# Reworked last-chunk MLP tail: per-tile hand-offs between TensorE, ScalarE and VectorE on new semaphores

A Trainium2 kernel in raw Bass, reviewed for correctness before it was run.

## The reference

~~~python
import numpy as np
import jax
import jax.numpy as jnp
def _softmax(x, axis=-1):
    return jax.nn.softmax(x, axis=axis)
def _gelu(x):
    return jax.nn.gelu(x, approximate=True)
def _silu(x):
    return jax.nn.silu(x)
def _sigmoid(x):
    return jax.nn.sigmoid(x)
def _layernorm(x, axis=-1, eps=1e-05):
    m = jnp.mean(x, axis=axis, keepdims=True)
    v = jnp.var(x, axis=axis, keepdims=True)
    return (x - m) / jnp.sqrt(v + eps)
def _scatter_add(tgt, idx, src, axis=0):
    return tgt.at[idx].add(src)
def _segment_sum(src, seg, n):
    return jax.ops.segment_sum(src, seg, n)
kernel_name = 'mk_dlrm_tower_d1_rec_r8_cc7332'
def setup_inputs(seed: int=0):
    np.random.seed(seed)
    _w = jnp.asarray
    def _rec_inputs():
        import jax
        import jax.numpy as jnp
        _tk = jax.random.key(seed)
        dense_ctx = jax.random.normal(jax.random.fold_in(_tk, 190), (512, 16), jnp.float32)
        ids = jnp.stack([jax.random.randint(jax.random.fold_in(_tk, 200 + f), (512,), 0, v, jnp.int32) for f, v in enumerate([125000, 1000, 12500, 1000, 1250, 12500, 12500, 1000, 12500, 125000, 1250, 1250, 12500, 1250, 1000, 1000, 1250, 125000, 12500, 1000, 1000, 1250, 1250, 12500, 12500, 1250, 1000, 1000, 1000, 1000, 1250, 1000])], axis=1)
        tbl_0 = 0.05 * jax.random.normal(jax.random.fold_in(_tk, 500 + 0), (125000, 64), jnp.float32)
        tbl_1 = 0.05 * jax.random.normal(jax.random.fold_in(_tk, 500 + 1), (1000, 64), jnp.float32)
        tbl_2 = 0.05 * jax.random.normal(jax.random.fold_in(_tk, 500 + 2), (12500, 64), jnp.float32)
        tbl_3 = 0.05 * jax.random.normal(jax.random.fold_in(_tk, 500 + 3), (1000, 64), jnp.float32)
        tbl_4 = 0.05 * jax.random.normal(jax.random.fold_in(_tk, 500 + 4), (1250, 64), jnp.float32)
        tbl_5 = 0.05 * jax.random.normal(jax.random.fold_in(_tk, 500 + 5), (12500, 64), jnp.float32)
        tbl_6 = 0.05 * jax.random.normal(jax.random.fold_in(_tk, 500 + 6), (12500, 64), jnp.float32)
        tbl_7 = 0.05 * jax.random.normal(jax.random.fold_in(_tk, 500 + 7), (1000, 64), jnp.float32)
        tbl_8 = 0.05 * jax.random.normal(jax.random.fold_in(_tk, 500 + 8), (12500, 64), jnp.float32)
        tbl_9 = 0.05 * jax.random.normal(jax.random.fold_in(_tk, 500 + 9), (125000, 64), jnp.float32)
        tbl_10 = 0.05 * jax.random.normal(jax.random.fold_in(_tk, 500 + 10), (1250, 64), jnp.float32)
        tbl_11 = 0.05 * jax.random.normal(jax.random.fold_in(_tk, 500 + 11), (1250, 64), jnp.float32)
        tbl_12 = 0.05 * jax.random.normal(jax.random.fold_in(_tk, 500 + 12), (12500, 64), jnp.float32)
        tbl_13 = 0.05 * jax.random.normal(jax.random.fold_in(_tk, 500 + 13), (1250, 64), jnp.float32)
        tbl_14 = 0.05 * jax.random.normal(jax.random.fold_in(_tk, 500 + 14), (1000, 64), jnp.float32)
        tbl_15 = 0.05 * jax.random.normal(jax.random.fold_in(_tk, 500 + 15), (1000, 64), jnp.float32)
        tbl_16 = 0.05 * jax.random.normal(jax.random.fold_in(_tk, 500 + 16), (1250, 64), jnp.float32)
        tbl_17 = 0.05 * jax.random.normal(jax.random.fold_in(_tk, 500 + 17), (125000, 64), jnp.float32)
        tbl_18 = 0.05 * jax.random.normal(jax.random.fold_in(_tk, 500 + 18), (12500, 64), jnp.float32)
        tbl_19 = 0.05 * jax.random.normal(jax.random.fold_in(_tk, 500 + 19), (1000, 64), jnp.float32)
        tbl_20 = 0.05 * jax.random.normal(jax.random.fold_in(_tk, 500 + 20), (1000, 64), jnp.float32)
        tbl_21 = 0.05 * jax.random.normal(jax.random.fold_in(_tk, 500 + 21), (1250, 64), jnp.float32)
        tbl_22 = 0.05 * jax.random.normal(jax.random.fold_in(_tk, 500 + 22), (1250, 64), jnp.float32)
        tbl_23 = 0.05 * jax.random.normal(jax.random.fold_in(_tk, 500 + 23), (12500, 64), jnp.float32)
        tbl_24 = 0.05 * jax.random.normal(jax.random.fold_in(_tk, 500 + 24), (12500, 64), jnp.float32)
        tbl_25 = 0.05 * jax.random.normal(jax.random.fold_in(_tk, 500 + 25), (1250, 64), jnp.float32)
        tbl_26 = 0.05 * jax.random.normal(jax.random.fold_in(_tk, 500 + 26), (1000, 64), jnp.float32)
        tbl_27 = 0.05 * jax.random.normal(jax.random.fold_in(_tk, 500 + 27), (1000, 64), jnp.float32)
        tbl_28 = 0.05 * jax.random.normal(jax.random.fold_in(_tk, 500 + 28), (1000, 64), jnp.float32)
        tbl_29 = 0.05 * jax.random.normal(jax.random.fold_in(_tk, 500 + 29), (1000, 64), jnp.float32)
        tbl_30 = 0.05 * jax.random.normal(jax.random.fold_in(_tk, 500 + 30), (1250, 64), jnp.float32)
        tbl_31 = 0.05 * jax.random.normal(jax.random.fold_in(_tk, 500 + 31), (1000, 64), jnp.float32)
        _rk = jax.random.fold_in(_tk, 7)
        W_top1 = 0.0441942 * jax.random.normal(jax.random.fold_in(_tk, 801), (512, 512), jnp.float32)
        W_top2 = 0.0441942 * jax.random.normal(jax.random.fold_in(_tk, 802), (512, 256), jnp.float32)
        W_top3 = 0.0625 * jax.random.normal(jax.random.fold_in(_tk, 803), (256, 1), jnp.float32)
        b_top1 = jnp.zeros((512,), jnp.float32)
        b_top2 = jnp.zeros((256,), jnp.float32)
        return (dense_ctx, ids, tbl_0, tbl_1, tbl_2, tbl_3, tbl_4, tbl_5, tbl_6, tbl_7, tbl_8, tbl_9, tbl_10, tbl_11, tbl_12, tbl_13, tbl_14, tbl_15, tbl_16, tbl_17, tbl_18, tbl_19, tbl_20, tbl_21, tbl_22, tbl_23, tbl_24, tbl_25, tbl_26, tbl_27, tbl_28, tbl_29, tbl_30, tbl_31, W_top1, b_top1, W_top2, b_top2, W_top3)
    dense_ctx, ids, tbl_0, tbl_1, tbl_2, tbl_3, tbl_4, tbl_5, tbl_6, tbl_7, tbl_8, tbl_9, tbl_10, tbl_11, tbl_12, tbl_13, tbl_14, tbl_15, tbl_16, tbl_17, tbl_18, tbl_19, tbl_20, tbl_21, tbl_22, tbl_23, tbl_24, tbl_25, tbl_26, tbl_27, tbl_28, tbl_29, tbl_30, tbl_31, W_top1, b_top1, W_top2, b_top2, W_top3 = _rec_inputs()
    def _L0_rec_setup():
        import jax, jax.numpy as jnp
        import numpy as np
        FIELDS = 32
        EMBED = 64
        BATCH = 1024
        PAIR = FIELDS * (FIELDS - 1) // 2
        def _pair_ids(fields):
            pairs = np.array([(i, j) for i in range(fields - 1) for j in range(i + 1, fields)], dtype=np.int32)
            return (jnp.asarray(pairs[:, 0]), jnp.asarray(pairs[:, 1]))
        key = jax.random.key(seed)
        k1, k2 = jax.random.split(key)
        inputs = jax.random.normal(k1, (BATCH, FIELDS, EMBED), dtype=jnp.float32)
        w = 0.05 * jax.random.normal(k2, (PAIR, EMBED, EMBED), dtype=jnp.float32)
        return {'inputs': inputs, 'w': w}
    _L0_rec_all = _L0_rec_setup()
    _L0_rec_in = {k: v for k, v in _L0_rec_all.items() if k in ('w',)}
    del _L0_rec_all
    return {'dense_ctx': dense_ctx, 'ids': ids, 'tbl_0': tbl_0, 'tbl_1': tbl_1, 'tbl_2': tbl_2, 'tbl_3': tbl_3, 'tbl_4': tbl_4, 'tbl_5': tbl_5, 'tbl_6': tbl_6, 'tbl_7': tbl_7, 'tbl_8': tbl_8, 'tbl_9': tbl_9, 'tbl_10': tbl_10, 'tbl_11': tbl_11, 'tbl_12': tbl_12, 'tbl_13': tbl_13, 'tbl_14': tbl_14, 'tbl_15': tbl_15, 'tbl_16': tbl_16, 'tbl_17': tbl_17, 'tbl_18': tbl_18, 'tbl_19': tbl_19, 'tbl_20': tbl_20, 'tbl_21': tbl_21, 'tbl_22': tbl_22, 'tbl_23': tbl_23, 'tbl_24': tbl_24, 'tbl_25': tbl_25, 'tbl_26': tbl_26, 'tbl_27': tbl_27, 'tbl_28': tbl_28, 'tbl_29': tbl_29, 'tbl_30': tbl_30, 'tbl_31': tbl_31, 'W_top1': W_top1, 'b_top1': b_top1, 'W_top2': W_top2, 'b_top2': b_top2, 'W_top3': W_top3, 'L0_rec_w': _L0_rec_in['w']}
def reference(dense_ctx, ids, tbl_0, tbl_1, tbl_2, tbl_3, tbl_4, tbl_5, tbl_6, tbl_7, tbl_8, tbl_9, tbl_10, tbl_11, tbl_12, tbl_13, tbl_14, tbl_15, tbl_16, tbl_17, tbl_18, tbl_19, tbl_20, tbl_21, tbl_22, tbl_23, tbl_24, tbl_25, tbl_26, tbl_27, tbl_28, tbl_29, tbl_30, tbl_31, W_top1, b_top1, W_top2, b_top2, W_top3, L0_rec_w):
    import jax
    import jax.numpy as jnp
    def _L0_rec_ref(inputs, w):
        import jax, jax.numpy as jnp
        import numpy as np
        FIELDS = 32
        EMBED = 64
        BATCH = 1024
        PAIR = FIELDS * (FIELDS - 1) // 2
        def _pair_ids(fields):
            pairs = np.array([(i, j) for i in range(fields - 1) for j in range(i + 1, fields)], dtype=np.int32)
            return (jnp.asarray(pairs[:, 0]), jnp.asarray(pairs[:, 1]))
        ids_x, ids_y = _pair_ids(FIELDS)
        p = inputs[:, ids_x, :]
        q = inputs[:, ids_y, :]
        pw = jnp.einsum('bpi,pij->bpj', p, w)
        out = jnp.einsum('bpj,bpj->bp', pw, q)
        return out
    e = jnp.stack([tbl_0[ids[:, 0]], tbl_1[ids[:, 1]], tbl_2[ids[:, 2]], tbl_3[ids[:, 3]], tbl_4[ids[:, 4]], tbl_5[ids[:, 5]], tbl_6[ids[:, 6]], tbl_7[ids[:, 7]], tbl_8[ids[:, 8]], tbl_9[ids[:, 9]], tbl_10[ids[:, 10]], tbl_11[ids[:, 11]], tbl_12[ids[:, 12]], tbl_13[ids[:, 13]], tbl_14[ids[:, 14]], tbl_15[ids[:, 15]], tbl_16[ids[:, 16]], tbl_17[ids[:, 17]], tbl_18[ids[:, 18]], tbl_19[ids[:, 19]], tbl_20[ids[:, 20]], tbl_21[ids[:, 21]], tbl_22[ids[:, 22]], tbl_23[ids[:, 23]], tbl_24[ids[:, 24]], tbl_25[ids[:, 25]], tbl_26[ids[:, 26]], tbl_27[ids[:, 27]], tbl_28[ids[:, 28]], tbl_29[ids[:, 29]], tbl_30[ids[:, 30]], tbl_31[ids[:, 31]]], axis=1)
    z = _L0_rec_ref(e, L0_rec_w)
    z = z.reshape(z.shape[0], -1)
    h = jnp.concatenate([z, dense_ctx], axis=1)
    h = jnp.maximum(h @ W_top1 + b_top1, 0.0)
    h = jnp.maximum(h @ W_top2 + b_top2, 0.0)
    y = h @ W_top3
    return y
_drawn_inputs = setup_inputs
def setup_inputs(seed=0):
    import zlib
    import numpy as np
    out = dict(_drawn_inputs(seed))
    spreads = {'b_top1': (0.0, 0.1), 'b_top2': (0.0, 0.1)}
    factors = {'tbl_0': 6.385,
     'tbl_1': 6.276,
     'tbl_2': 6.088,
     'tbl_3': 6.251,
     'tbl_4': 4.962,
     'tbl_5': 6.122,
     'tbl_6': 5.944,
     'tbl_7': 5.289,
     'tbl_8': 5.962,
     'tbl_9': 5.735,
     'tbl_10': 6.242,
     'tbl_11': 5.129,
     'tbl_12': 5.207,
     'tbl_13': 5.271,
     'tbl_14': 5.662,
     'tbl_15': 5.547,
     'tbl_16': 5.424,
     'tbl_17': 6.175,
     'tbl_18': 5.146,
     'tbl_19': 5.368,
     'tbl_20': 5.792,
     'tbl_21': 5.583,
     'tbl_22': 5.76,
     'tbl_23': 6.19,
     'tbl_24': 6.027,
     'tbl_25': 5.515,
     'tbl_26': 5.587,
     'tbl_27': 6.062,
     'tbl_28': 5.813,
     'tbl_29': 5.884,
     'tbl_30': 5.893,
     'tbl_31': 5.97}
    for name, (base, spread) in spreads.items():
        noise = np.random.default_rng([zlib.crc32(name.encode()), seed]).standard_normal(out[name].shape)
        drawn = base * np.exp(spread * noise) if base else spread * noise
        out[name] = jnp.asarray(drawn.astype(out[name].dtype))
    for name, factor in factors.items():
        out[name] = (out[name] * factor).astype(out[name].dtype)
    return out
~~~

## The kernel before

This version passed the check below.

~~~python
from contextlib import ExitStack
import numpy as np
import concourse.bass as bass
from concourse import mybir
F32 = mybir.dt.float32
I32 = mybir.dt.int32
U32 = mybir.dt.uint32
ALU = mybir.AluOpType
ACT = mybir.ActivationFunctionType
AXIS = mybir.AxisListType
P = 128
FIELDS = 32
EMB = 64
BATCH = 512
BCH = BATCH // P
DENSE = 16
H1, H2 = 512, 256
N1, N2 = H1 // P, H2 // P
KP = FIELDS // 2
UNITS = []
for _j in range(KP // 4):
    UNITS += [("four", _k, 4 * _m) for _k in range(4 * _j, 4 * _j + 4) for _m in range(_j)]
    UNITS += [("a", 4 * _j + 3, 4 * _j), ("b", 4 * _j + 3, 4 * _j)]
NU = len(UNITS)
NS = BCH * NU
TURNED = [3, 4, 5, 8, 9, 10, 11, 12, 18, 19, 21, 22, 24, 27, 28, 29]
SUMMED = [u for u in range(NU) if u not in TURNED]
NT, NA = len(TURNED), len(SUMMED)
ZCH = 4
ZA = 2
Z_ORDER = [z for z in range(ZCH) if z >= ZA] + list(range(ZA))
assert NU == 32 and NT == 16 and all(UNITS[u][0] == "four" for u in TURNED)
assert ZCH * P == FIELDS * (FIELDS - 1) // 2 + DENSE
TURN_AT = [TURNED, [5, 6, 7, 8, 9, 14, 16, 17, 18, 19, 20, 21, 22, 23, 26, 29], [2, 6, 7, 8, 9, 10, 14, 16, 17, 22, 23, 24, 26, 27, 28, 30], [0, 5, 9, 10, 11, 13, 14, 15, 18, 19, 20, 22, 23, 24, 25, 26]]
ORDER = []
for _c in range(BCH):
    _b, _a = iter(TURNED), iter(SUMMED)
    ORDER += [next(_b) if _i in TURN_AT[_c] else next(_a) for _i in range(NU)]
STEP = {(_t // NU, _u): _t for _t, _u in enumerate(ORDER)}
ROWS = [[('act', 5), ('dve', 4), ('act', 11), ('dve', 8), ('act', 15), ('act', 15), ('act', 21), ('dve', 21), ('act', 23), ('act', 29), ('act', 32), ('dve', 29), ('dve', 31), ('act', 38), ('dve', 38), ('act', 38)],
        [('act', 41), ('dve', 39), ('act', 45), ('dve', 43), ('act', 50), ('dve', 49), ('dve', 52), ('act', 51), ('dve', 52), ('act', 54), ('act', 61), ('act', 62), ('act', 67), ('act', 71), ('act', 71), ('dve', 65)],
        [('dve', 71), ('act', 78), ('act', 83), ('act', 86), ('act', 86), ('act', 92), ('dve', 80), ('act', 98), ('dve', 88), ('dve', 91), ('dve', 91), ('dve', 91), ('pool', 31), ('pool', 31), ('act', 99), ('act', 100)],
        [('pool', None), ('dve', 104), ('act', 107), ('act', 110), ('pool', None), ('pool', None), ('act', 112), ('pool', None), ('act', 116), ('act', 120), ('pool', None), ('dve', 118), ('pool', None), ('dve', 122), ('act', 122), ('pool', None)]]
Z_LAST = 31
def step_a(a):
    return STEP[a // NA, SUMMED[a % NA]]
def step_b(b):
    return STEP[b // NT, TURNED[b % NT]]
def row_summer(b):
    return ROWS[b // NT][b % NT][0]
def rows_done(b, engine):
    return sum(row_summer(v) == engine for v in range(b + 1))
STREAMS_B = ((0, 3, 1, 0), (3, 0, 2, 3))
def slot_of(u, bank, slot):
    kind, k, m = UNITS[u]
    if kind == "four":
        return k, m + slot, False
    if kind == "a":
        return m + (slot + 3) % 4, m + slot, False
    x, y = STREAMS_B[bank][slot], bank + slot // 2 + slot % 2
    return m + x, m + y, x == y
def z_row(u, bank, slot, r):
    if u in TURNED:
        b = TURNED.index(u)
        return (ZA + b // 8) * P + b % 8 * 16 + 8 * bank + 2 * slot + r
    return slot % 2 * P + 32 * (2 * bank + slot // 2) + 2 * SUMMED.index(u) + r
UR = 3
PR = 9
RB = 10
EC = 2
WU = 4
W_AT_ONCE = 2
XN = [1, 4, 4, 4]
GROUPS = [(c, k, XN[c]) for c in range(BCH) for k in range(0, KP, XN[c])]
NG = len(GROUPS)
X_AT = [[-1, -1, -1, -1, -1, 1, 2, 4, 6, 8, 9, 12, 13, 14, 16, 23],
        [27, 33, 39, 46],
        [58, 60, 70, 74],
        [83, 91, 99, 105]]
MLP_AT = [(7, 11, 20, 23, 30), (14, 16, 22, 29, 31), (14, 18, 22, 25, 27)]
USERS = [(at, "x", g) for g, at in enumerate(at for of_chunk in X_AT for at in of_chunk)]
USERS += [((c + 1) * NU + at, what, c) for c in range(BCH - 1) for what, at in zip(("z", "l1a", "l1b", "l2", "l3"), MLP_AT[c])]
USERS += [((BCH - 1) * NU + Z_LAST, "z", BCH - 1)] + [(NS, what, BCH - 1) for what in ("l1a", "l2", "l3")]
USERS.sort(key=lambda v: (v[0], v[1] != "x", v[2]))
TURNS = {t: [v[1:] for v in USERS if v[0] == t] for t in range(-1, NS)}
PLACE = {v[1:]: i for i, v in enumerate(USERS)}
GROUP_OF = {(c, k + i): g for g, (c, k, n) in enumerate(GROUPS) for i in range(n)}
SUMS_AT = ((1, 4, 5, 9, 21, 29, 31), (1, 6, 8, 10, 17, 22), (2, 7, 11, 12, 27), (5, 9, 14, 27, 28, 31))
SUMS_LATE = 2
SUMS, _a = {}, 0
for _t in range(NS):
    if _t % NU in SUMS_AT[_t // NU]:
        SUMS[_t] = [a for a in range(_a, BCH * NA) if step_a(a) <= _t - SUMS_LATE and a // NA == _a // NA]
        _a += len(SUMS[_t])
SUMS[NS] = list(range(_a, BCH * NA))
Z_LATE = [2, 2, 1]
Z_OUT = [Z_LATE[c] + min(t for t in SUMS if (c + 1) * NA - 1 in SUMS[t]) for c in range(BCH - 1)]
def dlrm_tower(nc, tables, ids, w, dense, w1, b1, w2, b2, w3, ident, out):
    with ExitStack() as ctx:
        def sb(name, shape, dt=F32):
            return ctx.enter_context(nc.sbuf_tensor(name, shape, dt))
        def ps(name, shape):
            return ctx.enter_context(nc.psum_tensor(name, shape, F32))
        def sem(name):
            return ctx.enter_context(nc.semaphore(name))
        idx = sb("idx", [P, BCH, FIELDS], I32)
        identity = sb("identity", [P, P])
        emb = sb("emb", [P, EC, FIELDS, EMB])
        eT = sb("eT", [P, EC, KP, P])
        ws = sb("ws", [P, NU, 4, P])
        prod = sb("prod", [P, PR, 2, 4, P])
        turned = sb("turned", [P, RB, 2 * 4 * 2, EMB])
        zB = sb("zB", [P, 2, NT * 16])
        select = sb("select", [P, 64])
        zT = sb("zT", [P, ZCH, BATCH])
        w1s = sb("w1s", [P, ZCH, H1])
        w2s = sb("w2s", [P, N1, H2])
        w3s = sb("w3s", [P, N2])
        b1s = sb("b1s", [P, N1])
        b2s = sb("b2s", [P, N2])
        h1 = sb("h1", [P, N1, P])
        h2 = sb("h2", [P, N2, P])
        y = sb("y", [1, BATCH])
        pu = ps("pu", [P, UR, 2, 4, P])
        pt = ps("pt", [P, 4, P])
        pz = ps("pz", [P, ZA, P])
        s_idx = sem("idx_in")
        s_ident = sem("identity_in")
        s_emb = [sem(f"emb_in{i}") for i in range(BCH * KP)]
        s_w = [sem(f"w_in{i}") for i in range(NU // WU)]
        s_dense = sem("dense_in")
        s_mlp = sem("mlp_in")
        zeroed = sem("select_zeroed")
        selected = sem("select_ready")
        xt_ready = sem("transposed")
        zt_ready = sem("z_transposed")
        pt_read = sem("pt_read")
        rows_act = sem("rows_by_scalar")
        rows_dve = sem("rows_by_vector")
        halved = sem("halved_by_gpsimd")
        rows_pool = sem("rows_by_gpsimd")
        u_ready = sem("u_ready")
        mult_done = sem("mult_done")
        sum_done = sem("sum_done")
        z_out = sem("z_in_sbuf")
        h1_ready = sem("h1_ready")
        h1_dve = sem("h1_by_vector")
        h2_ready = sem("h2_ready")
        h2_dve = sem("h2_by_vector")
        y_ready = sem("y_ready")
        stored = sem("stored")
        block = ctx.enter_context(nc.Block())
        last = BCH - 1
        def cols(c):
            return slice(c * P, (c + 1) * P)
        def by_vector(c, n, of):
            return c == last and n >= of // 2
        def l1_out(c, n):
            if c < last or n == 0:
                return pt[:, n, :]
            return pu[:, (NS + 1) % UR, 0, 0, :] if n == 1 else pu[:, NS % UR, n - 2, 0, :]
        def l2_out(c, n):
            return pu[:, (NS + 1) % UR, 1, 0, :] if by_vector(c, n, N2) else pt[:, n, :]
        @block.sync
        def _(sp):
            sp.dma_start(idx[:], ids).then_inc(s_idx, 16)
            sp.dma_start(identity[:], ident).then_inc(s_ident, 16)
            for g in range(NU // WU):
                if g >= W_AT_ONCE:
                    sp.wait_ge(s_emb[2 * (g - W_AT_ONCE) + 1], 16 * 2)
                sp.dma_start(ws[:, g * WU:(g + 1) * WU, :, :].rearrange("p u s i -> p (u s i)"),
                             w[:, g * WU:(g + 1) * WU, :, :].rearrange("p u s i -> p (u s i)")).then_inc(s_w[g], 16)
            sp.wait_ge(s_emb[KP - 1], 16 * 2)
            sp.dma_start(zT[:, 0:ZA, :], dense).then_inc(s_dense, 16)
            sp.dma_start(w1s[:], w1).then_inc(s_mlp, 16)
            sp.dma_start(w2s[:], w2).then_inc(s_mlp, 16)
            sp.dma_start(w3s[:], w3).then_inc(s_mlp, 16)
            sp.dma_start(b1s[:], b1).then_inc(s_mlp, 16)
            sp.dma_start(b2s[:], b2).then_inc(s_mlp, 16)
            sp.wait_ge(pt_read, len(USERS))
            sp.dma_start(out, y[:]).then_inc(stored, 16)
            sp.wait_ge(stored, 16)
        @block.gpsimd
        def _(pool):
            def row_sums(b):
                pool.wait_ge(mult_done, step_b(b) + 1)
                if b >= 2 * NT:
                    pool.wait_ge(zt_ready, b // NT - 1)
                halves = rows_done(b - 1, "pool") * 5
                t = turned[:, b % RB, :, :]
                for i in range(5):
                    n = EMB >> i + 1
                    if i:
                        pool.wait_ge(halved, halves + i)
                    nc.gpsimd.tensor_tensor(t[:, :, 0:n], t[:, :, 0:n], t[:, :, n:2 * n], ALU.add).then_inc(halved, 1)
                pool.wait_ge(halved, halves + 5)
                z = zB[:, b // NT % 2, b % NT * 16:b % NT * 16 + 16]
                nc.gpsimd.tensor_tensor(z, t[:, :, 0], t[:, :, 1], ALU.add).then_inc(rows_pool, 1)
            pool.wait_ge(s_idx, 16)
            for c in range(BCH):
                for x in range(FIELDS):
                    if c:
                        pool.wait_ge(u_ready, (c - 1) * NU + x + 1)
                    if c >= EC and x == 0:
                        pool.wait_ge(mult_done, (c - EC + 1) * NU)
                    nc.gpsimd.indirect_dma_start(
                        out=emb[:, c % EC, x, :], out_offset=None, in_=tables[x],
                        in_offset=bass.IndirectOffsetOnAxis(ap=idx[:, c, x:x + 1].bitcast(U32), axis=0),
                    ).then_inc(s_emb[c * KP + x // 2], 16)
                    for b in range((c - 1) * NT, c * NT):
                        if c and ROWS[b // NT][b % NT] == ("pool", x):
                            row_sums(b)
            for b in range(last * NT, BCH * NT):
                if row_summer(b) == "pool":
                    row_sums(b)
        @block.scalar
        def _(act):
            def copy_x(g):
                c, k, n = GROUPS[g]
                act.wait_ge(xt_ready, g + 1)
                if c >= EC:
                    act.wait_ge(mult_done, (c - EC + 1) * NU)
                nc.scalar.copy(eT[:, c % EC, k:k + n, :], pt[:, 0:n, :]).then_inc(pt_read, 1)
            def row_sums(b, half):
                act.wait_ge(mult_done, step_b(b) + 1)
                if b >= 2 * NT:
                    act.wait_ge(zt_ready, b // NT - 1)
                for v in range(8 * half, 8 * half + 8):
                    t = turned[:, b % RB, v, :]
                    i = nc.scalar.activation(t, t, ACT.Copy, accum_out=zB[:, b // NT % 2, b % NT * 16 + v:b % NT * 16 + v + 1])
                if half:
                    i.then_inc(rows_act, 1)
            def copy_z(c):
                act.wait_ge(zt_ready, c + 1)
                nc.scalar.copy(zT[:, ZA:ZCH, cols(c)], pt[:, 0:ZCH - ZA, :]).then_inc(pt_read, 1)
            def layer1(c, half):
                act.wait_ge(h1_ready, 2 * c + half + 1)
                act.wait_ge(s_mlp, 16 * 5)
                if c:
                    act.wait_ge(h2_ready, c)
                for n in range(2 * half, 2 * half + 2):
                    i = nc.scalar.activation(h1[:, n, :], l1_out(c, n), ACT.Relu, bias=b1s[:, n:n + 1])
                i.then_inc(pt_read, 1)
            def layer2(c):
                act.wait_ge(h2_ready, c + 1)
                if c:
                    act.wait_ge(y_ready, c)
                for n in range(N2):
                    if not by_vector(c, n, N2):
                        i = nc.scalar.activation(h2[:, n, :], l2_out(c, n), ACT.Relu, bias=b2s[:, n:n + 1])
                i.then_inc(pt_read, 1)
            def layer3(c):
                act.wait_ge(y_ready, c + 1)
                nc.scalar.copy(y[:, cols(c)], pt[0:1, 0, :]).then_inc(pt_read, 1)
            def through_pt(what, v):
                if what == "x":
                    copy_x(v)
                elif what == "z":
                    copy_z(v)
                elif what == "l1a":
                    layer1(v, 0)
                elif what == "l1b":
                    layer1(v, 1)
                elif what == "l2":
                    layer2(v)
                else:
                    layer3(v)
            for t in range(-1, NS):
                for user in TURNS.get(t, ()):
                    through_pt(*user)
                for b in range(BCH * NT):
                    for half in range(2):
                        if row_summer(b) == "act" and t == min(ROWS[b // NT][b % NT][1], NS - NU + Z_LAST - 1):
                            row_sums(b, half)
            layer1(last, 0)
            layer2(last)
            layer3(last)
        @block.vector
        def _(dve):
            nc.vector.memset(select[:], 0.0).then_inc(zeroed, 1)
            dve.wait_ge(zeroed, 1)
            nc.vector.memset(select[0:EMB, 30:31], 1.0).then_inc(selected, 1)
            nc.vector.memset(select[EMB:P, 31:32], 1.0).then_inc(selected, 1)
            def multiply(t):
                c, i = t // NU, ORDER[t]
                kind, k, m = UNITS[i]
                u = pu[:, t % UR, :, :, :]
                dve.wait_ge(u_ready, t + 1)
                if i in TURNED:
                    b = c * NT + TURNED.index(i)
                    if b >= RB:
                        dve.wait_ge(rows_act, rows_done(b - RB, "act"))
                        dve.wait_ge(rows_dve, rows_done(b - RB, "dve"))
                        if rows_done(b - RB, "pool"):
                            dve.wait_ge(rows_pool, rows_done(b - RB, "pool"))
                    e = emb[:, c % EC:c % EC + 1, 2 * m:2 * m + 8, :].rearrange("p o f i -> p o (f i)").broadcast_to([P, 2, 4 * P])
                    nc.vector.tensor_tensor(turned[:, b % RB, :, :].rearrange("p (x f) i -> p x (f i)", x=2),
                                            u.rearrange("p x s i -> p x (s i)"), e, ALU.mult).then_inc(mult_done, 1)
                    return
                a = c * NA + SUMMED.index(i)
                p = prod[:, a % PR, :, :, :]
                dve.wait_ge(pt_read, PLACE["x", GROUP_OF[c, k]] + 1)
                if a >= PR:
                    dve.wait_ge(sum_done, a - PR + 1)
                if kind == "b":
                    e = eT[:, c % EC, m, :]
                    e = bass.AP(e.tensor, e.offset, [e.ap[0], [P, 2], [P, 2], [1, 2 * P]])
                    nc.vector.tensor_tensor(p.rearrange("p x (h s) b -> p x h (s b)", h=2),
                                            u.rearrange("p x (h s) b -> p x h (s b)", h=2), e, ALU.mult).then_inc(mult_done, 1)
                else:
                    e = eT[:, c % EC:c % EC + 1, m:m + 4, :].rearrange("p o s b -> p o (s b)").broadcast_to([P, 2, 4 * P])
                    nc.vector.tensor_tensor(p.rearrange("p x s b -> p x (s b)"), u.rearrange("p x s b -> p x (s b)"), e,
                                            ALU.mult).then_inc(mult_done, 1)
            def row_sums(b):
                dve.wait_ge(mult_done, step_b(b) + 1)
                if b >= 2 * NT:
                    dve.wait_ge(zt_ready, b // NT - 1)
                nc.vector.tensor_reduce(zB[:, b // NT % 2, b % NT * 16:b % NT * 16 + 16], turned[:, b % RB, :, :],
                                        axis=AXIS.X, op=ALU.add).then_inc(rows_dve, 1)
            def z_rows(c):
                dve.wait_ge(s_dense, 16)
                dve.wait_ge(sum_done, (c + 1) * NA)
                nc.vector.tensor_tensor(zT[:, 0:ZA, cols(c)], pz[:], zT[:, 0:ZA, cols(c)], ALU.add).then_inc(z_out, 1)
            for t in range(NS):
                multiply(t)
                for b in range(BCH * NT):
                    if ROWS[b // NT][b % NT] == ("dve", t):
                        row_sums(b)
                if t in Z_OUT:
                    z_rows(Z_OUT.index(t))
            z_rows(last)
            dve.wait_ge(h1_ready, 2 * BCH)
            for n in range(N1 // 2, N1):
                nc.vector.tensor_scalar(h1[:, n, :], l1_out(last, n), b1s[:, n:n + 1], 0.0, ALU.add,
                                        ALU.max).then_inc(h1_dve, 1)
            dve.wait_ge(h2_ready, BCH)
            for n in range(N2 // 2, N2):
                nc.vector.tensor_scalar(h2[:, n, :], l2_out(last, n), b2s[:, n:n + 1], 0.0, ALU.add,
                                        ALU.max).then_inc(h2_dve, 1)
        @block.tensor
        def _(pe):
            def pt_free(what, v):
                if PLACE[what, v]:
                    pe.wait_ge(pt_read, PLACE[what, v])
            def transpose_x(g):
                c, k, n = GROUPS[g]
                pt_free("x", g)
                for i in range(n):
                    pe.wait_ge(s_emb[c * KP + k + i], 16 * 2)
                    mm = nc.tensor.transpose(pt[:, i, :], emb[:, c % EC, 2 * (k + i):2 * (k + i) + 2, :].rearrange("p f e -> p (f e)"),
                                             identity[:])
                mm.then_inc(xt_ready, 1)
            def transpose_z(c):
                pt_free("z", c)
                pe.wait_ge(rows_act, rows_done(c * NT + NT - 1, "act"))
                pe.wait_ge(rows_dve, rows_done(c * NT + NT - 1, "dve"))
                if rows_done(c * NT + NT - 1, "pool"):
                    pe.wait_ge(rows_pool, rows_done(c * NT + NT - 1, "pool"))
                for i in range(ZCH - ZA):
                    mm = nc.tensor.transpose(pt[:, i, :], zB[:, c % 2, i * P:(i + 1) * P], identity[:])
                mm.then_inc(zt_ready, 1)
            def products(t):
                c, u = t // NU, ORDER[t]
                if c == 0:
                    pe.wait_ge(s_w[u // WU], 16)
                pe.wait_ge(pt_read, PLACE["x", GROUP_OF[c, UNITS[u][1]]] + 1)
                if t >= UR:
                    pe.wait_ge(mult_done, t - UR + 1)
                if u in TURNED:
                    for bank in range(2):
                        rows = slice(EMB * bank, EMB * (bank + 1))
                        i = nc.tensor.matmul(pu[:, t % UR, bank, :, :], eT[rows, c % EC, UNITS[u][1], :], ws[rows, u, :, :],
                                             start=True, stop=True)
                    i.then_inc(u_ready, 1)
                    return
                for slot in range(4):
                    for bank in range(2):
                        k = slot_of(u, bank, slot)[0]
                        rows = slice(EMB * bank, EMB * (bank + 1))
                        i = nc.tensor.matmul(pu[:, t % UR, bank, slot, :], ws[rows, u, slot, :], eT[rows, c % EC, k, :],
                                             start=True, stop=True)
                i.then_inc(u_ready, 1)
            def sums(a):
                c, i = divmod(a, NA)
                pe.wait_ge(mult_done, step_a(a) + 1)
                if i == 0 and c:
                    pe.wait_ge(z_out, c)
                for turn in range(2):
                    for bank in range(2):
                        g = 2 * bank + turn
                        mm = nc.tensor.matmul(pz[32 * g:32 * g + 32, :, :], select[:, 30 - 2 * i:62 - 2 * i],
                                              prod[:, a % PR, bank, 2 * turn:2 * turn + 2, :], start=(i == 0), stop=(i == NA - 1))
                mm.then_inc(sum_done, 1)
            def layer1(c, ns, zs):
                for n in ns:
                    for z in zs:
                        i = nc.tensor.matmul(l1_out(c, n), w1s[:, z, n * P:(n + 1) * P], zT[:, z, cols(c)],
                                             start=(z == Z_ORDER[0]), stop=(z == Z_ORDER[-1]))
                    if z == Z_ORDER[-1] and n % 2:
                        i.then_inc(h1_ready, 1)
            def layer2(c):
                for n in range(N2):
                    for i in range(N1):
                        if by_vector(c, i, N1):
                            pe.wait_ge(h1_dve, i - 1)
                        else:
                            pe.wait_ge(pt_read, PLACE["l1a" if i < 2 else "l1b", c] + 1)
                        mm = nc.tensor.matmul(l2_out(c, n), w2s[:, i, n * P:(n + 1) * P], h1[:, i, :],
                                              start=(i == 0), stop=(i == N1 - 1))
                mm.then_inc(h2_ready, 1)
            def layer3(c):
                for i in range(N2):
                    if by_vector(c, i, N2):
                        pe.wait_ge(h2_dve, i)
                    else:
                        pe.wait_ge(pt_read, PLACE["l2", c] + 1)
                    mm = nc.tensor.matmul(pt[0:1, 0, :], w3s[:, i:i + 1], h2[:, i, :], start=(i == 0), stop=(i == N2 - 1))
                mm.then_inc(y_ready, 1)
            def through_pt(what, v):
                if what == "x":
                    transpose_x(v)
                elif what == "z":
                    transpose_z(v)
                elif what == "l1a":
                    pt_free("l1a", v)
                    pe.wait_ge(s_mlp, 16 * 5)
                    pe.wait_ge(z_out, v + 1)
                    layer1(v, (0, 1), Z_ORDER)
                elif what == "l1b":
                    pt_free("l1b", v)
                    layer1(v, (2, 3), Z_ORDER)
                elif what == "l2":
                    pt_free("l2", v)
                    layer2(v)
                else:
                    pt_free("l3", v)
                    layer3(v)
            pe.wait_ge(s_ident, 16)
            pe.wait_ge(selected, 2)
            for user in TURNS[-1]:
                through_pt(*user)
            for t in range(NS):
                products(t)
                for user in TURNS[t]:
                    through_pt(*user)
                for a in SUMS.get(t, ()):
                    sums(a)
            pt_free("l1a", last)
            pe.wait_ge(mult_done, NS - 1)
            layer1(last, (0, 2, 3, 1), Z_ORDER[:ZCH - ZA])
            for a in SUMS[NS]:
                sums(a)
            pe.wait_ge(z_out, BCH)
            layer1(last, range(N1), Z_ORDER[ZCH - ZA:])
            through_pt("l2", last)
            through_pt("l3", last)
def kernel(**inputs):
    import concourse.bacc as bacc
    from concourse.bass_utils import run_bass_kernel_spmd
    w = np.asarray(inputs["L0_rec_w"])
    pair = {}
    for i in range(FIELDS - 1):
        for j in range(i + 1, FIELDS):
            pair[i, j] = len(pair)
    w_blocks = np.zeros((2, EMB, NU, 4, 2, EMB), np.float32)
    rows = np.zeros(ZCH * P, np.int64)
    dense_rows = []
    for u in range(NU):
        for slot in range(4):
            for bank in range(2):
                k, m, same = slot_of(u, bank, slot)
                for r in range(2):
                    row = z_row(u, bank, slot, r)
                    if same and r == bank:
                        rows[row] = len(pair) + len(dense_rows)
                        dense_rows.append(row)
                        continue
                    x, y = 2 * k + bank, 2 * m + r
                    block = w[pair[min(x, y), max(x, y)]]
                    w_blocks[bank, :, u, slot, r, :] = block if x < y else block.T
                    rows[row] = pair[min(x, y), max(x, y)]
    w1 = np.asarray(inputs["W_top1"])[rows].reshape(ZCH, P, H1).transpose(1, 0, 2)
    dense = np.zeros((ZA * P, BATCH), np.float32)
    dense[dense_rows] = np.asarray(inputs["dense_ctx"]).T
    dense = dense.reshape(ZA, P, BATCH).transpose(1, 0, 2)
    arrays = {
        "ids": np.asarray(inputs["ids"]).reshape(BCH, P, FIELDS).transpose(1, 0, 2),
        "w": w_blocks.reshape(P, NU, 4, P),
        "dense": dense,
        "w1": w1,
        "b1": np.asarray(inputs["b_top1"]).reshape(N1, P).T,
        "w2": np.asarray(inputs["W_top2"]).reshape(N1, P, H2).transpose(1, 0, 2),
        "b2": np.asarray(inputs["b_top2"]).reshape(N2, P).T,
        "w3": np.asarray(inputs["W_top3"]).reshape(N2, P).T,
        "ident": np.eye(P, dtype=np.float32),
    }
    for f in range(FIELDS):
        arrays[f"tbl_{f}"] = np.asarray(inputs[f"tbl_{f}"])
    arrays = {f"in_{k}": np.ascontiguousarray(v) for k, v in arrays.items()}
    nc = bacc.Bacc("TRN2", target_bir_lowering=False, num_devices=1)
    aps = {k[3:]: nc.dram_tensor(k, v.shape, mybir.dt.from_np(v.dtype), kind="ExternalInput").ap()
           for k, v in arrays.items()}
    out = nc.dram_tensor("out_y", (BATCH, 1), F32, kind="ExternalOutput").ap()
    dlrm_tower(nc, [aps[f"tbl_{f}"] for f in range(FIELDS)], aps["ids"], aps["w"], aps["dense"],
               aps["w1"], aps["b1"], aps["w2"], aps["b2"], aps["w3"], aps["ident"],
               out.rearrange("b o -> o b"))
    r = run_bass_kernel_spmd(nc, [arrays], core_ids=[0])
    return r.results[0]["out_y"]
~~~

## The change

The change shortens the serial tail of the last batch chunk, where layers 1, 2 and 3 run with nothing left to overlap. Each layer-1 output tile is announced as soon as it is complete, in the order `L1_LAST = (0, 2, 1, 3)`, so ScalarE takes tiles 0 and 1 while VectorE takes tiles 2 and 3. Layer 2 then consumes `h1` tiles as they arrive, accumulating both outputs side by side, and layer 3 takes each half of `h2` as it becomes ready. The tail leaves the shared `pt_read` sequence and uses its own semaphores, and the early half of layer 1 starts after fewer multiplies.

~~~diff
--- before.py
+++ after.py
@@ -79,9 +79,9 @@
         [83, 91, 99, 105]]
 MLP_AT = [(7, 11, 20, 23, 30), (14, 16, 22, 29, 31), (14, 18, 22, 25, 27)]
 USERS = [(at, "x", g) for g, at in enumerate(at for of_chunk in X_AT for at in of_chunk)]
 USERS += [((c + 1) * NU + at, what, c) for c in range(BCH - 1) for what, at in zip(("z", "l1a", "l1b", "l2", "l3"), MLP_AT[c])]
-USERS += [((BCH - 1) * NU + Z_LAST, "z", BCH - 1)] + [(NS, what, BCH - 1) for what in ("l1a", "l2", "l3")]
+USERS += [((BCH - 1) * NU + Z_LAST, "z", BCH - 1)]
 USERS.sort(key=lambda v: (v[0], v[1] != "x", v[2]))
 TURNS = {t: [v[1:] for v in USERS if v[0] == t] for t in range(-1, NS)}
 PLACE = {v[1:]: i for i, v in enumerate(USERS)}
 GROUP_OF = {(c, k + i): g for g, (c, k, n) in enumerate(GROUPS) for i in range(n)}
@@ -143,25 +143,29 @@
         mult_done = sem("mult_done")
         sum_done = sem("sum_done")
         z_out = sem("z_in_sbuf")
         h1_ready = sem("h1_ready")
+        h1_last = sem("h1_of_last_chunk")
+        h1_act = sem("h1_by_scalar")
         h1_dve = sem("h1_by_vector")
         h2_ready = sem("h2_ready")
+        h2_last = sem("h2_of_last_chunk")
+        h2_act = sem("h2_by_scalar")
         h2_dve = sem("h2_by_vector")
         y_ready = sem("y_ready")
+        y_last = sem("y_of_last_chunk")
         stored = sem("stored")
         block = ctx.enter_context(nc.Block())
         last = BCH - 1
         def cols(c):
             return slice(c * P, (c + 1) * P)
-        def by_vector(c, n, of):
-            return c == last and n >= of // 2
+        L1_LAST = (0, 2, 1, 3)
         def l1_out(c, n):
             if c < last or n == 0:
                 return pt[:, n, :]
             return pu[:, (NS + 1) % UR, 0, 0, :] if n == 1 else pu[:, NS % UR, n - 2, 0, :]
         def l2_out(c, n):
-            return pu[:, (NS + 1) % UR, 1, 0, :] if by_vector(c, n, N2) else pt[:, n, :]
+            return pu[:, (NS + 1) % UR, 1, 0, :] if c == last and n == 1 else pt[:, n, :]
         @block.sync
         def _(sp):
             sp.dma_start(idx[:], ids).then_inc(s_idx, 16)
             sp.dma_start(identity[:], ident).then_inc(s_ident, 16)
@@ -176,9 +180,9 @@
             sp.dma_start(w2s[:], w2).then_inc(s_mlp, 16)
             sp.dma_start(w3s[:], w3).then_inc(s_mlp, 16)
             sp.dma_start(b1s[:], b1).then_inc(s_mlp, 16)
             sp.dma_start(b2s[:], b2).then_inc(s_mlp, 16)
-            sp.wait_ge(pt_read, len(USERS))
+            sp.wait_ge(y_last, 1)
             sp.dma_start(out, y[:]).then_inc(stored, 16)
             sp.wait_ge(stored, 16)
         @block.gpsimd
         def _(pool):
@@ -245,10 +249,9 @@
                 act.wait_ge(h2_ready, c + 1)
                 if c:
                     act.wait_ge(y_ready, c)
                 for n in range(N2):
-                    if not by_vector(c, n, N2):
-                        i = nc.scalar.activation(h2[:, n, :], l2_out(c, n), ACT.Relu, bias=b2s[:, n:n + 1])
+                    i = nc.scalar.activation(h2[:, n, :], l2_out(c, n), ACT.Relu, bias=b2s[:, n:n + 1])
                 i.then_inc(pt_read, 1)
             def layer3(c):
                 act.wait_ge(y_ready, c + 1)
                 nc.scalar.copy(y[:, cols(c)], pt[0:1, 0, :]).then_inc(pt_read, 1)
@@ -271,11 +274,17 @@
                 for b in range(BCH * NT):
                     for half in range(2):
                         if row_summer(b) == "act" and t == min(ROWS[b // NT][b % NT][1], NS - NU + Z_LAST - 1):
                             row_sums(b, half)
-            layer1(last, 0)
-            layer2(last)
-            layer3(last)
+            act.wait_ge(h2_ready, last)
+            for n in range(N1 // 2):
+                act.wait_ge(h1_last, L1_LAST.index(n) + 1)
+                nc.scalar.activation(h1[:, n, :], l1_out(last, n), ACT.Relu, bias=b1s[:, n:n + 1]).then_inc(h1_act, 1)
+            act.wait_ge(y_ready, last)
+            act.wait_ge(h2_last, 1)
+            nc.scalar.activation(h2[:, 0, :], l2_out(last, 0), ACT.Relu, bias=b2s[:, 0:1]).then_inc(h2_act, 1)
+            act.wait_ge(y_ready, BCH)
+            nc.scalar.copy(y[:, cols(last)], pt[0:1, 0, :]).then_inc(y_last, 1)
         @block.vector
         def _(dve):
             nc.vector.memset(select[:], 0.0).then_inc(zeroed, 1)
             dve.wait_ge(zeroed, 1)
@@ -328,16 +337,14 @@
                         row_sums(b)
                 if t in Z_OUT:
                     z_rows(Z_OUT.index(t))
             z_rows(last)
-            dve.wait_ge(h1_ready, 2 * BCH)
             for n in range(N1 // 2, N1):
+                dve.wait_ge(h1_last, L1_LAST.index(n) + 1)
                 nc.vector.tensor_scalar(h1[:, n, :], l1_out(last, n), b1s[:, n:n + 1], 0.0, ALU.add,
                                         ALU.max).then_inc(h1_dve, 1)
-            dve.wait_ge(h2_ready, BCH)
-            for n in range(N2 // 2, N2):
-                nc.vector.tensor_scalar(h2[:, n, :], l2_out(last, n), b2s[:, n:n + 1], 0.0, ALU.add,
-                                        ALU.max).then_inc(h2_dve, 1)
+            dve.wait_ge(h2_last, 2)
+            nc.vector.tensor_scalar(h2[:, 1, :], l2_out(last, 1), b2s[:, 1:2], 0.0, ALU.add, ALU.max).then_inc(h2_dve, 1)
         @block.tensor
         def _(pe):
             def pt_free(what, v):
                 if PLACE[what, v]:
@@ -390,31 +397,23 @@
                         g = 2 * bank + turn
                         mm = nc.tensor.matmul(pz[32 * g:32 * g + 32, :, :], select[:, 30 - 2 * i:62 - 2 * i],
                                               prod[:, a % PR, bank, 2 * turn:2 * turn + 2, :], start=(i == 0), stop=(i == NA - 1))
                 mm.then_inc(sum_done, 1)
-            def layer1(c, ns, zs):
-                for n in ns:
-                    for z in zs:
-                        i = nc.tensor.matmul(l1_out(c, n), w1s[:, z, n * P:(n + 1) * P], zT[:, z, cols(c)],
-                                             start=(z == Z_ORDER[0]), stop=(z == Z_ORDER[-1]))
-                    if z == Z_ORDER[-1] and n % 2:
-                        i.then_inc(h1_ready, 1)
+            def layer1(c, n, zs):
+                for z in zs:
+                    i = nc.tensor.matmul(l1_out(c, n), w1s[:, z, n * P:(n + 1) * P], zT[:, z, cols(c)],
+                                         start=(z == Z_ORDER[0]), stop=(z == Z_ORDER[-1]))
+                return i
             def layer2(c):
                 for n in range(N2):
                     for i in range(N1):
-                        if by_vector(c, i, N1):
-                            pe.wait_ge(h1_dve, i - 1)
-                        else:
-                            pe.wait_ge(pt_read, PLACE["l1a" if i < 2 else "l1b", c] + 1)
+                        pe.wait_ge(pt_read, PLACE["l1a" if i < 2 else "l1b", c] + 1)
                         mm = nc.tensor.matmul(l2_out(c, n), w2s[:, i, n * P:(n + 1) * P], h1[:, i, :],
                                               start=(i == 0), stop=(i == N1 - 1))
                 mm.then_inc(h2_ready, 1)
             def layer3(c):
+                pe.wait_ge(pt_read, PLACE["l2", c] + 1)
                 for i in range(N2):
-                    if by_vector(c, i, N2):
-                        pe.wait_ge(h2_dve, i)
-                    else:
-                        pe.wait_ge(pt_read, PLACE["l2", c] + 1)
                     mm = nc.tensor.matmul(pt[0:1, 0, :], w3s[:, i:i + 1], h2[:, i, :], start=(i == 0), stop=(i == N2 - 1))
                 mm.then_inc(y_ready, 1)
             def through_pt(what, v):
                 if what == "x":
@@ -424,12 +423,14 @@
                 elif what == "l1a":
                     pt_free("l1a", v)
                     pe.wait_ge(s_mlp, 16 * 5)
                     pe.wait_ge(z_out, v + 1)
-                    layer1(v, (0, 1), Z_ORDER)
+                    layer1(v, 0, Z_ORDER)
+                    layer1(v, 1, Z_ORDER).then_inc(h1_ready, 1)
                 elif what == "l1b":
                     pt_free("l1b", v)
-                    layer1(v, (2, 3), Z_ORDER)
+                    layer1(v, 2, Z_ORDER)
+                    layer1(v, 3, Z_ORDER).then_inc(h1_ready, 1)
                 elif what == "l2":
                     pt_free("l2", v)
                     layer2(v)
                 else:
@@ -444,17 +445,34 @@
                 for user in TURNS[t]:
                     through_pt(*user)
                 for a in SUMS.get(t, ()):
                     sums(a)
-            pt_free("l1a", last)
+            pe.wait_ge(pt_read, len(USERS))
+            layer1(last, 0, Z_ORDER[:ZCH - ZA])
+            pe.wait_ge(mult_done, NS - 2)
+            for n in (2, 3):
+                layer1(last, n, Z_ORDER[:ZCH - ZA])
             pe.wait_ge(mult_done, NS - 1)
-            layer1(last, (0, 2, 3, 1), Z_ORDER[:ZCH - ZA])
+            layer1(last, 1, Z_ORDER[:ZCH - ZA])
             for a in SUMS[NS]:
                 sums(a)
             pe.wait_ge(z_out, BCH)
-            layer1(last, range(N1), Z_ORDER[ZCH - ZA:])
-            through_pt("l2", last)
-            through_pt("l3", last)
+            for n in L1_LAST:
+                layer1(last, n, Z_ORDER[ZCH - ZA:]).then_inc(h1_last, 1)
+            for i in L1_LAST:
+                if i < N1 // 2:
+                    pe.wait_ge(h1_act, i + 1)
+                else:
+                    pe.wait_ge(h1_dve, i - N1 // 2 + 1)
+                for n in range(N2):
+                    mm = nc.tensor.matmul(l2_out(last, n), w2s[:, i, n * P:(n + 1) * P], h1[:, i, :],
+                                          start=(i == L1_LAST[0]), stop=(i == L1_LAST[-1]))
+                    if i == L1_LAST[-1]:
+                        mm.then_inc(h2_last, 1)
+            pe.wait_ge(h2_act, 1)
+            nc.tensor.matmul(pt[0:1, 0, :], w3s[:, 0:1], h2[:, 0, :], start=True, stop=False)
+            pe.wait_ge(h2_dve, 1)
+            nc.tensor.matmul(pt[0:1, 0, :], w3s[:, 1:2], h2[:, 1, :], start=False, stop=True).then_inc(y_ready, 1)
 def kernel(**inputs):
     import concourse.bacc as bacc
     from concourse.bass_utils import run_bass_kernel_spmd
     w = np.asarray(inputs["L0_rec_w"])
~~~

## The check

The check is the build for the chip, then a run in the instruction-level simulator with its race detector on. The run must end, and the outputs must be finite and agree with the reference within bounds. The ways it can end:

A. it passes
B. a data race: two accesses to the same memory (SBUF, PSUM or DRAM) that nothing orders, a PSUM bank conflict among them
C. a semaphore race: a wait that different increments can meet, or an increment or clear that is not ordered with a wait and can change what the wait sees
D. deadlock or hang: instructions wait on each other for ever, whether the build finds the cycle, the simulator stops, or the run times out
E. NaN or inf turns up in an output or on the way
F. wrong values: finite, but they differ from the reference by more than the check allows
G. a read of memory that was never written or still holds another tile's data, or an access out of bounds
H. the build refuses the kernel: no space, an operand or instruction that the hardware rules do not allow, or a check of the builder such as low-precision accumulation
I. the chip stops the program with an error

## The review, before the run

**Turn list.** `USERS` loses the three entries at `NS`, which sorted last, so every other `PLACE` is unchanged. All remaining users lie in `TURNS[-1..127]`, and ScalarE increments `pt_read` once for each. `pe.wait_ge(pt_read, len(USERS))` therefore asks for the number that the old `pt_free("l1a", last)` asked for. It covers `copy_z(3)`, so both `pt` and `zT[:, 2:4, cols(last)]` are settled.

**PSUM placement.** `NS % UR` is 2 and `(NS + 1) % UR` is 0.
- Layer-1 tile 0 is in `pt`, tile 1 in `pu[0]` bank 0, and tiles 2 and 3 in `pu[2]` banks 0 and 1.
- Layer-2 output 0 is in `pt`, and output 1 in `pu[0]` bank 1.
- Each `[4, P]` fp32 block is one 2 KiB bank, so the four layer-1 groups that stay open through `SUMS[NS]` cannot clear each other's bits. `pz` is a separate tensor.

**Early reuse of `pu`, the place that deserves the least trust.** Slot 2 was last used by t=125, and its multiply brings `mult_done` to 126. `pe.wait_ge(mult_done, NS - 2)` is exactly 126. Slot 0 was last used by t=126, which needs 127, and `NS - 1` gives it before tile 1 is written. That wait also covers `pu[0]` bank 1 for layer 2. VectorE may still be reading slot 1 for t=127, but nothing in the tail touches slot 1.

**`h1_last`.** TensorE alone increments it: tile 0 gives 1, tile 2 gives 2, tile 1 gives 3, tile 3 gives 4. ScalarE waits for 1 and 3, VectorE for 2 and 4, by `L1_LAST.index(n) + 1`. Each reader drains a bank that TensorE has left.

**`h1_act` and `h1_dve`.** Layer 2 visits tiles 0, 2, 1, 3 and waits for act 1, dve 1, act 2, dve 2. These match the producers' order. The first layer-2 matmul overwrites `pt`, and `h1_act >= 1` proves ScalarE has finished reading layer-1 tile 0 there. While ScalarE reads `pu[0]` bank 0, TensorE writes only `pt`, `pu[0]` bank 1 and `pu[2]` bank 1.

**`h2_last`, `h2_act` and `h2_dve`.** At tile 3, output 0 gives 1 and output 1 gives 2. ScalarE takes `pt` after 1, and VectorE takes `pu[0]` bank 1 after 2. Layer 3 overwrites `pt` only after `h2_act >= 1`, and it reads `h2[:, 1, :]` only after `h2_dve >= 1`.

**Reuse of `h1` and `h2`.** ScalarE waits for `h2_ready >= 3` and `y_ready >= 3`, both met by chunk 2. VectorE has no such wait of its own. However, `h1_last` and `h2_last` come from TensorE instructions issued after chunk 2's layers 2 and 3, and those had waited for the older ScalarE writes.

**Biases.** VectorE never waits on `s_mlp`, as before. The order comes through TensorE, which waited for `16 * 5` in chunk 0.

**Output store.** `y_last` is raised by the last ScalarE instruction, so the three earlier `y` slices are complete. The kernel already relies on in-order completion in `row_sums`, where one increment stands for sixteen activations.

**Chunks 0 to 2.** `layer1(v, 1, ...)` and `layer1(v, 3, ...)` each raise `h1_ready`, two per chunk, which matches `2 * c + half + 1`. No use of `by_vector` remains, and all `PLACE` lookups for layers 1 to 3 are for c < 3.

**Deadlock.** The chain is `copy_z`, partial layer 1, remaining sums, `z_rows(last)`, rest of layer 1, ScalarE and VectorE, layer 2, both again, layer 3, then copy and store. No engine waits for something behind its own wait. `y_ready` reaches 4, which is the value ScalarE asks for.

**Semaphores and numerics.** About 100 semaphores are named, against the 256 per core that the Trainium skill's main page lists, of which some are reserved. Each new one has a single incrementing engine. Start and stop flags fall on the first and last member of each group. Only the fp32 summation order of layer 2 changes.

Chances: A 95%, B 2%, C 1%, D 0.5%, E 0.2%, F 0.5%, G 0.3%, H 0.4%, I 0.1%.

Forecast: A.

## The result

The version passed the check. It also gave the right result on a Trainium2 chip.

## Which parts matter

Each of these was run through the same check:

- the change without its part at lines 428 to 456 (from `layer1(v, (0, 1), Z_ORDER)`) of the kernel before: was refused by the build ("ValueError: Slice must be None, int, slice, DynSlice, or RuntimeValue /   line 444, in _: through_pt(*user) /   line 427, in through_pt: layer1(v, (0, 1), Z_ORDER)")

## Why

The pass and the correct chip run show that the version as a whole holds. The line-by-line reasons below come from the code. No run shown removes a single wait, so the slips named are not run.

**The shared `pt` bank.** `USERS` now has 28 transpose groups, 15 entries for chunks 0 to 2 and one final "z", 44 in all. ScalarE raises `pt_read` once for each. `pe.wait_ge(pt_read, len(USERS))` therefore asks for 44, the old `PLACE["l1a", last]`. It covers the last `copy_z`, which both frees `pt` and fills `zT[:, 2:4, cols(last)]`. Keeping the three removed entries would have made TensorE wait for 47, which nothing reaches.

**The earlier reuse of `pu`.** `NS` is 128 and `UR` is 3. Tiles 2 and 3 go to slot 2, last multiplied at t=125, so 126 multiplies must be complete. `pe.wait_ge(mult_done, NS - 2)` asks for exactly that. Tile 1 goes to slot 0, last used at t=126, and `pe.wait_ge(mult_done, NS - 1)` asks for 127. The first wait finds its count already met: `SUMS[127]` ends with the unit multiplied at t=125, and `sums` waits for `step_a(a) + 1`, which is 126. The second wait is the first on TensorE to ask for 127. One less there would let TensorE write tile 1 into slot 0 while VectorE still read it for t=126.

**Accumulation groups open together.** The four layer-1 groups stay open across the remaining sums. They lie in `pt`, `pu` slot 0 bank 0, and `pu` slot 2 banks 0 and 1. Layer 2 now loops over tiles outside and outputs inside, so its two groups are open at once as well. They lie in `pt` and in `pu` slot 0 bank 1, because of `if c == last and n == 1` in `l2_out`. With both outputs in `pt`, the second group's start would clear the first group's written bits, as the Trainium skill's PSUM page describes. The next matmul of the first group would then overwrite its partial sum.

**Hand-off counts.** Finishing tiles in the order 0, 2, 1, 3 raises `h1_last` to 1, 2, 3, 4. ScalarE waits for 1 and 3, VectorE for 2 and 4, through `L1_LAST.index(n) + 1`. Waiting for `n + 1` would have let ScalarE read tile 1 from count 2, when only tiles 0 and 2 are known to be finished. Layer 2 waits on `h1_act` 1, `h1_dve` 1, `h1_act` 2, `h1_dve` 2, in producer order. The first of these also shows that `pt` has been read before layer 2 overwrites it. `pe.wait_ge(h2_act, 1)` does the same before layer 3.

**The output store.** `sp.wait_ge(y_last, 1)` is enough for all four slices of `y`. TensorE waited for 44 on `pt_read`, which includes the three earlier `layer3` copies. Its last `y_ready` increment comes after that wait, and it releases the copy that raises `y_last`.

**The run with a part left out.** Without the part at lines 428 to 456, the old call `layer1(v, (0, 1), Z_ORDER)` met the new `layer1(c, n, zs)`, which takes one tile number. The build refused the tuple with "Slice must be None, int, slice, DynSlice, or RuntimeValue". This shows that the call sites and the new signature must change together. It does not test any semaphore or bank.

Nothing shown measures whether the tail became faster.

## On a chip

A correct result on a Trainium2 chip was reported for this version, so correctness there does not rest on the simulator alone. The PSUM page says that two engines meeting in one bank and quadrant raise an error or return wrong data; by the code the tail keeps concurrent accesses in different banks, but how often the chip was run and with what timing is not shown.

## The review in hindsight

The forecast was right. The deciding step was working out slot reuse with numbers: "Slot 2 was last used by t=125, and its multiply brings `mult_done` to 126", matched against `NS - 2`, and slot 0 against `NS - 1`. The review did not note that the sums at t=127 already ask for 126, so of these two waits only the second adds an order. The bank placement and the orders of `h1_last`, `h1_act` and `h1_dve` closed the rest.

One argument was weaker than the code allows. For the store, the review says `y_last` "is raised by the last ScalarE instruction, so the three earlier `y` slices are complete", and leans on in-order completion within ScalarE. The code has an explicit semaphore chain: the earlier copies raise `pt_read`, TensorE waits for `len(USERS)`, and its final `y_ready` gates the last copy.

For the new layer-2 loop order it gave the placement and the waits. It did not state that two layer-2 groups are now open at once, which is one reason why output 1 needs a bank of its own. The conclusion there was correct.

## What to carry to other kernels

When a tail leaves a shared counter for semaphores of its own, recount both sides: what the old counter still reaches, and which earlier writes the new semaphore covers through a chain of waits. When loops are swapped so that several accumulation groups, each with its own start, are open at once, check that no two share a PSUM bank and quadrant, since a group's start clears the written bits of its whole bank in the quadrants it writes. When a helper's signature changes, change every call with it, as the refused build shows.
